# A change to a kernel

A Trainium2 kernel in Tile for eight cores. Each change is traced through the code before it is run; then its result is given, and at the end why.

## The kernel

This version passes the check below. Parts that the changes do not touch are left out, as marked.

~~~python
from concourse import bass, mybir
from concourse.libnrt import PhysicalAddress, get_dma_mask_from_physical, logical_to_physical_core_id
F32 = mybir.dt.float32
BF = mybir.dt.bfloat16
I32 = mybir.dt.int32
Alu = mybir.AluOpType
Act = mybir.ActivationFunctionType
AX = mybir.AxisListType
N = 120
def input_shard_spec():
    return {"x": (("core_a", "core_b", "hbm"), None, None)}
CHK=(15,31,47,63,79,95,103,111)
def make_ident(nc,sb):
    idf=sb.tile([128,128],F32,name="idf")
    nc.gpsimd.memset(idf[:],0.0)
    nc.gpsimd.affine_select(out=idf[:],in_=idf[:],compare_op=Alu.not_equal,fill=1.0,base=0,pattern=[[-1,128]],channel_multiplier=1)
    idb=sb.tile([128,128],BF,name="idb")
    nc.vector.tensor_copy(idb[:],idf[:])
    return idf,idb
def make_HT(nc,sb,idf):
    HT=[sb.tile([N+2,N+5],F32,name=f"HT{i}") for i in range(3)]
    for t in HT:
        nc.gpsimd.memset(t[:,N:N+2],0.0)
        nc.gpsimd.tensor_copy(t[:,N+2:N+4],idf[:N+2,N:N+2])
    nc.gpsimd.tensor_copy(HT[0][:,N:N+1],idf[:N+2,0:1])
    return HT
def setup_M(nc,sb,ps,adj,idf,idb,H0):
    a16=sb.tile([N,N],BF,name="a16")
    nc.sync.dma_start(out=a16[:],in_=adj[:,:])
    ones=sb.tile([N,1],BF,name="ones16"); nc.vector.memset(ones[:],1.0)
    onesf=sb.tile([N,1],F32,name="onesf"); nc.vector.memset(onesf[:],1.0)
    pat=ps.tile([N,N],F32,name="pa",tag="py")
    nc.tensor.matmul(pat[:],lhsT=a16[:],rhs=idb[:N,:N],start=True,stop=False)
    nc.tensor.matmul(pat[:],lhsT=idb[:N,:N],rhs=a16[:],start=False,stop=True)
    As=sb.tile([N,N],F32,name="As")
    dg=sb.tile([N,1],F32,name="dg"); rs=sb.tile([N,1],F32,name="rs")
    nc.vector.tensor_scalar(As[:],pat[:],0.5,None,op0=Alu.mult)
    nc.vector.reduce_sum(rs[:],pat[:],axis=AX.X)
    ra=sb.tile([N,1],F32,name="ra")
    nc.vector.tensor_reduce(ra[:],pat[:],axis=AX.X,op=Alu.add,apply_absolute_value=True)
    tmp=sb.tile([N,N],F32,name="tmpd")
    nc.vector.tensor_mul(tmp[:],a16[:],idf[:N,:N])
    nc.vector.reduce_sum(dg[:],tmp[:],axis=AX.X)
    deg=sb.tile([N,1],F32,name="deg")
    nc.vector.tensor_sub(deg[:],rs[:],dg[:])
    sq=sb.tile([N,1],F32,name="sqd")
    nc.scalar.activation(sq[:],deg[:],Act.Sqrt)
    y=sb.tile([N,1],F32,name="yd")
    nc.vector.reciprocal(y[:],sq[:])
    t=sb.tile([N,1],F32,name="td")
    nc.vector.tensor_scalar(t[:],y[:],y[:],deg[:],op0=Alu.mult,op1=Alu.mult)
    nc.vector.tensor_scalar(t[:],t[:],-0.5,1.5,op0=Alu.mult,op1=Alu.add)
    di=sb.tile([N,1],F32,name="di")
    nc.vector.tensor_mul(di[:],t[:],y[:])
    B=sb.tile([N,N],F32,name="Bd")
    nc.vector.tensor_scalar(B[:],As[:],di[:],None,op0=Alu.mult)
    gb=sb.tile([N,1],F32,name="gb")
    nc.vector.tensor_scalar(gb[:],ra[:],di[:],di[:],op0=Alu.mult,op1=Alu.mult)
    pt=ps.tile([N,N],F32,name="pt",tag="prr")
    nc.tensor.transpose(pt[:],B[:],idf[:N,:N])
    pg=ps.tile([N,N],F32,name="pgb",tag="pT")
    nc.tensor.matmul(pg[:],lhsT=gb[:].to_broadcast([N,N]),rhs=idf[:N,:N],start=True,stop=True)
    M0=sb.tile([N,N],F32,name="M0")
    nc.vector.tensor_scalar(M0[:],pt[:],di[:],None,op0=Alu.mult)
    nc.vector.tensor_mul(tmp[:],M0[:],M0[:])
    nc.vector.reduce_sum(rs[:],tmp[:],axis=AX.X)
    pf=ps.tile([N,1],F32,name="pf",tag="py")
    nc.tensor.matmul(pf[:],lhsT=rs[:].to_broadcast([N,N]),rhs=onesf[:],start=True,stop=True)
    nc.scalar.activation(sq[:],pf[:],Act.Sqrt,scale=1.0/N)
    bound=sb.tile([N,1],F32,name="bound"); nc.vector.reduce_max(bound[:],pg[:],axis=AX.X)
    nc.vector.reciprocal(y[:],sq[:])
    scl=sb.tile([N,1],F32,name="scl"); nc.vector.tensor_copy(scl[:],y[:])
    nc.vector.tensor_scalar(H0,M0[:],y[:],None,op0=Alu.mult)
    nc.gpsimd.tensor_scalar(bound[:],bound[:],scl[:],0.5,op0=Alu.mult,op1=Alu.mult)
    return scl,bound
def lanczos(nc,sb,ps,HT,H0,idf,fill,mid,minor,after):
    V=nc.vector
    G=64
    RNp=sb.tile([N,G+N],F32,name="RN"); Yp=sb.tile([N,G+N],F32,name="Y")
    nc.gpsimd.memset(RNp[:,0:G],0.0); nc.gpsimd.memset(Yp[:,0:G],0.0)
    RN=RNp[:,G:G+N]; Y=Yp[:,G:G+N]
    TT=[sb.tile([G+4,2*N],F32,name=f"Tt{i}") for i in range(2)]
    for t in TT: nc.gpsimd.memset(t[:],0.0)
    PH=sb.tile([N,N],F32,name="PH"); IV=sb.tile([N,N],F32,name="IV")
    WT=sb.tile([N,N+1,4],F32,name="WT"); ZT=sb.tile([N,N,4],F32,name="ZT")
    U2=sb.tile([N,N+1,2],F32,name="U2")
    E2n=sb.tile([N,N],F32,name="E2n")
    T_=dict(ZT=ZT,E2n=E2n)
    SK=sb.tile([N,N],F32,name="SK"); T_['SK']=SK; nc.gpsimd.memset(SK[:],1.0)
# ... lines 90 to 92 left out
    Hps=ps.tile([N,N],F32,name="Hps")
    nc.tensor.matmul(Hps[:],lhsT=idf[:N,:N],rhs=H0,start=True,stop=False,skip_group_check=True)
    mh=sb.tile([N,1],F32,name="mh"); nc.gpsimd.memset(mh[:],-0.5)
    C=HT[0]; nt=0; Hn=[]; pend=[]; upd=None
    for k in range(N):
        a=k%2; b=1-a
        if k+2 in CHK:
            sq=sb.tile([N,1],F32,name="sqk",bufs=2)
            nc.gpsimd.tensor_tensor(sq[:],PH[:,k:k+1],mh[:],op=Alu.pow)
        r=C[:N,N+a:N+a+1]
        py=ps.tile([N+2,1],F32,name="py")
# ... lines 104 to 107 left out
        q=ps.tile([N,5],F32,name="q",bufs=2)
        nc.tensor.matmul(q[:],lhsT=yv.to_broadcast([N+2,N]),rhs=C[:,N:N+5],start=True,stop=True)
        sl=list(fill(k,RN,PH)) if fill else []
        def slot():
            if sl: sl.pop(0)()
# ... lines 113 to 129 left out
        if k<N-1:
            ju=sb.tile([N,2],F32,name="ju",bufs=2)
            nx=Cn[:N,N+b:N+b+1]
            us,ys=U2[:,k,:],yv[:N,:]
            if k in CHK:
                u3=sb.tile([N,3],F32,name="u3",bufs=2)
# ... lines 136 to 145 left out
        if k<N-1:
            jk=sb.tile([N,4],F32,name="jk",bufs=2)
            V.tensor_tensor(U2[:,k+1,a:a+1],Cn[:N,N+a:N+a+1],WT[:,k,a:a+1],op=Alu.mult)
            slot()
            P=PH[:,k+1:k+2]
            if k in CHK:
                P=sb.tile([N,1],F32,name="Pk",bufs=2)[:]
            V.tensor_tensor_reduce(jk[:],q[:,0:4],ZT[:,k,:],op0=Alu.mult,op1=Alu.add,scale=-1.0,scalar=q[:,4:5],accum_out=P)
            if k in CHK:
                V.tensor_scalar(PH[:,k+1:k+2],P,sq[:],sq[:],op0=Alu.mult,op1=Alu.mult)
                rs=sb.tile([N,1],F32,name="rsk",bufs=2)
# ... lines 157 to 161 left out
        if k%4==3 and k<=N-6:
            pT=ps.tile([G+4,2*N],F32,name="pT")
            nc.tensor.transpose(pT[:,0:N],RNp[:,k-3:k+1+G],idf[:N,:N])
            nc.tensor.transpose(pT[:,N:2*N],Yp[:,k-3:k+1+G],idf[:N,:N])
            T=TT[k//4%2]
# ... lines 167 to 169 left out
        C=Cn
    return RN,PH,T_
K=32;HN=60
def consts(nc,sb,pid):
    c={}
    V=nc.gpsimd
    gi=sb.tile([N,K],I32,name="gi"); V.iota(gi[:],pattern=[[1,K]],base=0,channel_multiplier=K-1)
    c['g']=sb.tile([N,K],F32,name="gf"); V.tensor_copy(c['g'][:],gi[:])
    r8=sb.tile([N,8],I32,name="r8"); V.iota(r8[:],pattern=[[1,8]],base=0,channel_multiplier=0)
    rf=sb.tile([N,8],F32,name="r8f"); V.tensor_copy(rf[:],r8[:])
    rk=sb.tile([N,1],F32,name="rk"); V.tensor_copy(rk[:],rf[:,bass.ds(pid,1)])
    c['RT']=sb.tile([N,2*K+1],F32,name="RTs")
# ... lines 182 to 185 left out
    ji=sb.tile([N,1],I32,name="ji"); nc.gpsimd.iota(ji[:],pattern=[[0,1]],base=N-2,channel_multiplier=-2)
    c['j2']=sb.tile([N,1],F32,name="jf"); nc.gpsimd.tensor_copy(c['j2'][:],ji[:])
    jt=sb.tile([N,N],I32,name="jti"); nc.gpsimd.iota(jt[:],pattern=[[-2,N]],base=N-2,channel_multiplier=0)
    c['jt']=sb.tile([N,N],BF,name="jtb"); nc.gpsimd.tensor_copy(c['jt'][:],jt[:])
    bd=sb.tile([N,N],F32,name="bdf"); nc.gpsimd.memset(bd[:],0.0)
    nc.gpsimd.affine_select(out=bd[:],in_=bd[:],compare_op=Alu.not_equal,fill=1.0,base=0,pattern=[[-1,N]],channel_multiplier=1)
    nc.gpsimd.affine_select(out=bd[:],in_=bd[:],compare_op=Alu.not_equal,fill=-1.0,base=-1,pattern=[[-1,N]],channel_multiplier=1)
    c['bd']=sb.tile([N,N],BF,name="bdb"); nc.gpsimd.tensor_copy(c['bd'][:],bd[:])
    c['ones']=sb.tile([N,1],BF,name="onesb"); nc.gpsimd.memset(c['ones'][:],1.0)
    return c
def tables(nc,sb,ZT,E2n):
    D=sb.tile([N,N],F32,name="D"); [nc.scalar.copy(D[:,a:N:2],ZT[:,a:N:2,a]) for a in (0,1)]
    E=sb.tile([N,N],F32,name="E"); nc.scalar.activation(E[:,0:N-1],E2n[:,0:N-1],Act.Sqrt,scale=-1.0)
    return D,E
class Sturm:
    G=5
    def __init__(self,nc,sb,pc,c,bound,idb):
        self.nc,self.sb,self.c,self.idb=nc,sb,c,idb
        g=nc.gpsimd
        self.h=sb.tile([N,1],F32,name="h"); g.tensor_scalar(self.h[:],bound[:],2.002/(N*(K-1)),None,op0=Alu.mult)
        self.b0=sb.tile([N,1],F32,name="b0"); g.tensor_scalar(self.b0[:],bound[:],-1.001,None,op0=Alu.mult)
        self.h8=sb.tile([N,1],F32,name="h8"); g.tensor_scalar(self.h8[:],self.h[:],0.125,None,op0=Alu.mult)
        self.L=sb.tile([N,K],F32,name="L"); g.tensor_scalar(self.L[:],c['g'][:],self.h[:],self.b0[:],op0=Alu.mult,op1=Alu.add)
        self.PT=sb.tile([N,N,K],F32,name="PT"); self.S=sb.tile([N,N+1,K],BF,name="ST"); self.X=sb.tile([N,N,K],BF,name="XT")
        g.memset(self.PT[:,0,:],1.0); g.memset(self.S[:,0,:],1.0)
        self.pc=pc
        self.prev=None; self.cur=self.PT[:,0,:]
    def row(self,i):
        return self.PT[:,i,:] if i<N else self.c['RT'][:,K:2*K]
    def step(self,i,ZT,E2n,SK,chk):
        V=self.nc.vector; sb=self.sb
        d=ZT[:,i,i%2:i%2+1]; out=self.row(i+1); cur,prev=self.cur,self.prev
        self.prev,self.cur=cur,out
        if i==0:
            return [lambda: V.tensor_scalar(out,self.L[:],d,None,op0=Alu.subtract)]
        a=sb.tile([N,K],F32,name="at",bufs=2)
        def first():
            V.scalar_tensor_tensor(a[:],self.L[:],d,cur,op0=Alu.subtract,op1=Alu.mult)
            if chk: V.tensor_scalar(E2n[:,i-1:i],E2n[:,i-1:i],SK[:,i-1:i],SK[:,i-1:i],op0=Alu.mult,op1=Alu.mult)
        def second():
            V.scalar_tensor_tensor(out,prev,E2n[:,i-1:i],a[:],op0=Alu.mult,op1=Alu.add)
        return [first,second]
    def rescale(self):
        nc,sb=self.nc,self.sb; g=nc.gpsimd
        u=sb.tile([N,K],F32,name="ru",bufs=2); v=sb.tile([N,K],F32,name="rv",bufs=2)
        nc.scalar.activation(u[:],self.cur,Act.Abs); nc.scalar.activation(v[:],self.prev,Act.Abs)
        g.tensor_tensor(u[:],u[:],v[:],op=Alu.add)
        r=sb.tile([N,K],F32,name="rr",bufs=2)
        def inv(): nc.vector.reciprocal(r[:],u[:])
        def scale():
            a=sb.tile([N,K],F32,name="ra",bufs=2); b=sb.tile([N,K],F32,name="rb",bufs=2)
            nc.vector.tensor_tensor(a[:],self.cur,r[:],op=Alu.mult); nc.vector.tensor_tensor(b[:],self.prev,r[:],op=Alu.mult)
            self.cur,self.prev=a[:],b[:]
        return inv,scale
    def sign(self,a,b):
        if b==N+1:
            self.nc.scalar.activation(self.S[:,N,:],self.row(N),Act.Sign); b=N
        if a<b: self.nc.scalar.activation(self.S[:,a:b,:],self.PT[:,a:b,:],Act.Sign)
    def prod(self,a,b,e):
        e.tensor_tensor(self.X[:,a:b,:],self.S[:,a:b,:],self.S[:,a+1:b+1,:],op=Alu.mult)
    def count(self,a,b):
        self.nc.tensor.matmul(self.pc[:,0:(b-a)*K],lhsT=self.idb[:N,:N],rhs=self.X[:,a:b,:].rearrange("p a k -> p (a k)"),start=a==0,stop=b==N)
    def end(self):
        nc=self.nc
        nc.vector.reduce_sum(self.c['RT'][:,0:K],self.pc[:].rearrange("p (a k) -> p k a",k=K),axis=AX.X)
def eigvals(nc,sb,ps,c,st,between,swap):
    RT=c['RT']; h8,b0=st.h8,st.b0
    c0=sb.tile([N,N],BF,name="c0"); nc.vector.tensor_tensor(c0[:],RT[:,0:1].to_broadcast([N,N]),c['jt'][:],op=Alu.is_le)
    po=ps.tile([N,N],F32,name="poh",tag="py")
    nc.tensor.matmul(po[:],lhsT=c['bd'][:],rhs=c0[:],start=True,stop=True)
    oh=sb.tile([N,N],F32,name="ohs"); nc.vector.tensor_copy(oh[:],po[:])
    pr_=ps.tile([N,2*K+1],F32,name="prow",tag="py")
    nc.tensor.matmul(pr_[:],lhsT=oh[:],rhs=RT[:],start=True,stop=True)
    MY=c['MY']
    ci=sb.tile([N,K],F32,name="cin"); nc.vector.tensor_scalar(ci[:],pr_[:,0:K],c['j2'][:],None,op0=Alu.is_le)
    d=sb.tile([N,K-1],F32,name="cd"); nc.vector.tensor_tensor(d[:],ci[:,0:K-1],ci[:,1:K],op=Alu.subtract)
    ct=sb.tile([N,1],F32,name="ctn"); nc.vector.reduce_sum(ct[:],ci[:],axis=AX.X)
    jd=sb.tile([N,2,K-1],F32,name="jd")
    for e in range(2):
        nc.vector.tensor_tensor_reduce(jd[:,e,:],d[:],pr_[:,K+e:2*K-1+e],op0=Alu.mult,op1=Alu.add,scale=1.0,scalar=0.0,accum_out=MY[:,1+e:2+e])
    nc.vector.scalar_tensor_tensor(MY[:,0:1],ct[:],8.0,pr_[:,2*K:2*K+1],op0=Alu.mult,op1=Alu.add)
    EV=swap(MY)
    between()
    gx=sb.tile([N,1],F32,name="gx"); nc.vector.tensor_reduce(gx[:],EV[:,:,0],axis=AX.X,op=Alu.max)
    gn=sb.tile([N,1],F32,name="gn"); nc.vector.tensor_reduce(gn[:],EV[:,:,0],axis=AX.X,op=Alu.min)
    m=sb.tile([N,2,8],F32,name="evm")
    nc.vector.scalar_tensor_tensor(m[:,0,:],EV[:,:,0],gx[:],EV[:,:,1],op0=Alu.is_equal,op1=Alu.mult)
    nc.vector.scalar_tensor_tensor(m[:,1,:],EV[:,:,0],gn[:],EV[:,:,2],op0=Alu.is_equal,op1=Alu.mult)
    f=sb.tile([N,2],F32,name="evf"); nc.vector.tensor_reduce(f[:],m[:],axis=AX.X,op=Alu.add,apply_absolute_value=True)
    s=sb.tile([N,1],F32,name="evs"); nc.vector.scalar_tensor_tensor(s[:],f[:,0:1],1e-37,f[:,1:2],op0=Alu.add,op1=Alu.add)
    nc.vector.reciprocal(s[:],s[:])
    nc.vector.scalar_tensor_tensor(s[:],f[:,0:1],s[:],gx[:],op0=Alu.mult,op1=Alu.add)
    lam=sb.tile([N,1],F32,name="lam")
    nc.vector.tensor_scalar(lam[:],s[:],h8[:],b0[:],op0=Alu.mult,op1=Alu.add)
    return lam
NS=8;SL=15
class LuSigns:
    def __init__(self,nc,sb,ps,idf,DELB,n=60):
        self.a=(nc,sb,ps,DELB,n); self.j=0
        self.PF=sb.tile([N,n],F32,name="luPT"); nc.gpsimd.tensor_copy(self.PF[:],idf[:N,:n]); self.PT=self.PF[:n,:]
    def solve(self,RN,PH):
        nc,sb,ps,DELB,n=self.a; PT=self.PT; j=self.j
        sq=sb.tile([N,1],F32,name="lusq",bufs=2); nc.scalar.activation(sq[:],PH[:,j:j+1],Act.Sqrt)
        q=sb.tile([N,1],F32,name="luq",bufs=2); nc.gpsimd.tensor_tensor(q[:],RN[:,j:j+1],sq[:],op=Alu.mult)
        y=ps.tile([N,n],F32,name="luy",tag="lu")
        nc.tensor.matmul(y[:,j:n],lhsT=q[:].to_broadcast([N,N]),rhs=self.PF[:,j:n],start=True,stop=True)
        self.y=y
    def update(self):
        for f in self.parts(): f()
    def parts(self):
        nc,sb,ps,DELB,n=self.a; PT=self.PT; j=self.j; self.j+=1; y=self.y
        s2=sb.tile([N,1],F32,name="lus2",bufs=2)
        pv=sb.tile([n,1],F32,name="lupv",bufs=2)
        def first():
            nc.vector.tensor_scalar(s2[:],y[:,j:j+1],0.0,2.0,op0=Alu.is_ge,op1=Alu.mult)
            if j in (14,29,59):
                d=(14,29,59).index(j)
                nc.gpsimd.tensor_scalar(DELB[:,d:d+1],s2[:],-1.0,1.0,op0=Alu.mult,op1=Alu.add)
        def second():
            nc.vector.scalar_tensor_tensor(pv[:],s2[:n,:],-1.0,y[:n,j:j+1],op0=Alu.add,op1=Alu.add)
        def third():
            ys=sb.tile([n,n],F32,name="luys",bufs=2); nc.scalar.copy(ys[:,j+1:n],y[:n,j+1:n])
            rp=sb.tile([n,1],F32,name="lurp",bufs=2); nc.vector.reciprocal(rp[:],pv[:])
            l=sb.tile([n,1],F32,name="lul",bufs=2); nc.gpsimd.tensor_tensor(l[:],PT[:,j:j+1],rp[:],op=Alu.mult)
            u=sb.tile([n,n],F32,name="luu",bufs=2); nc.gpsimd.tensor_tensor(u[:,j+1:n],ys[:,j+1:n],l[:].to_broadcast([n,n-1-j]),op=Alu.mult)
            nc.gpsimd.tensor_tensor(PT[:,j+1:n],PT[:,j+1:n],u[:,j+1:n],op=Alu.subtract)
        return [first] if j==n-1 else [first,second,third]
def xconsts(nc,sb):
    c={}
    ii=sb.tile([N,N],I32,name="xii"); nc.gpsimd.iota(ii[:],pattern=[[1,N]],base=0,channel_multiplier=0)
    c['i']=sb.tile([N,N],F32,name="xif"); nc.gpsimd.tensor_copy(c['i'][:],ii[:])
    c['bw']=sb.tile([N,3,NS],F32,name="xbw"); nc.gpsimd.memset(c['bw'][:],0.0)
    nc.gpsimd.memset(c['bw'][:,0,0:4],1.0)
    for a in (0,1,4,5): nc.gpsimd.memset(c['bw'][:,1,a:a+1],1.0)
    for a in (0,2,4,6): nc.gpsimd.memset(c['bw'][:,2,a:a+1],1.0)
    return c
CUT=[[60]*8,[30,30,30,30,90,90,90,90],[15,15,45,45,75,75,105,105]]
def vprep(nc,sb,E2n,E):
    V=nc.vector; G_=nc.gpsimd; A=nc.scalar
    p={}
    rE=sb.tile([N,N+1],F32,name="rE"); p['rE']=rE
    G_.memset(rE[:],1.0)
    V.reciprocal(rE[:,1:N],E[:,0:N-1])
    Ep=sb.tile([N,N+1],F32,name="Ep"); G_.memset(Ep[:],0.0); A.copy(Ep[:,1:N],E[:,0:N-1])
    CM=sb.tile([N,2,N],F32,name="CM"); p['CM']=CM
    G_.tensor_tensor(CM[:,0,:],Ep[:,0:N],rE[:,1:N+1],op=Alu.mult)
    G_.tensor_tensor(CM[:,1,:],Ep[:,N:0:-1],rE[:,N-1::-1],op=Alu.mult)
    FB=sb.tile([N,2,2,NS,SL+2],F32,name="FBw"); p['FB']=FB
    G_.memset(FB[:,:,0,:,0:1],0.0); G_.memset(FB[:,:,0,:,1:2],1.0)
    G_.memset(FB[:,:,1,:,0:1],1.0); G_.memset(FB[:,:,1,:,1:2],0.0)
    e2s=sb.tile([N,3,NS],F32,name="e2s")
    for L in range(3):
        q=0
        while q<NS:
            w_=1
            while q+w_<NS and CUT[L][q+w_]==CUT[L][q]: w_+=1
            m=CUT[L][q]; G_.tensor_copy(e2s[:,L,q:q+w_],E2n[:,m-1:m].to_broadcast([N,w_])); q+=w_
    p['e2s']=e2s
    XX=sb.tile([N,2,NS,2,4],F32,name="XX"); LL=sb.tile([N,2,NS,4],F32,name="LL"); p['XX']=XX; p['LL']=LL
    G_.memset(LL[:],0.0); G_.memset(XX[:],1.0); G_.memset(XX[:,:,0,0,:],0.0)
    return p
def vectors(nc,sb,ps,xc,D,vp,lam,DELB,scl,idf,early):
    V=nc.vector; G_=nc.gpsimd; A=nc.scalar
    tt=lambda o,a,b,op,e=V: e.tensor_tensor(o,a,b,op=op)
    rE,CM,FB,XX,LL=(vp[n] for n in ('rE','CM','FB','XX','LL'))
    ld=sb.tile([N,N],F32,name="xld"); V.tensor_scalar(ld[:],D[:],-1.0,lam[:],op0=Alu.mult,op1=Alu.add)
    CA=sb.tile([N,2,N],F32,name="CA")
    tt(CA[:,0,:],ld[:],rE[:,1:N+1],Alu.mult); tt(CA[:,1,:],ld[:,N-1::-1],rE[:,N-1::-1],Alu.mult)
    lE=sb.tile([N,3,NS],F32,name="lE"); A.activation(lE[:],vp['e2s'][:],Act.Ln,scale=-2.0)
    def co(Tb,t,d):
        return Tb[:,d,:].rearrange("p (s t) -> p s t",t=SL)[:,:,t].unsqueeze(1).to_broadcast([N,2,NS])
    for t in range(SL):
        a=[sb.tile([N,2,NS],F32,name=f"xa{d}",bufs=2) for d in range(2)]; m=[sb.tile([N,2,NS],F32,name=f"xm{d}",bufs=2) for d in range(2)]
# ... lines 359 to 363 left out
    for s in range(1,NS):
        n=nlev(s); c=s-1
        u=[sb.tile([N,2,2,4],F32,name=f"su{r}",bufs=2) for r in range(2)]
        for so in range(2):
            tt(u[so][:,:,:,0:n],XX[:,:,c,1-so,0:n].unsqueeze(2).to_broadcast([N,2,2,n]),FB[:,:,so,c,SL:SL+2].unsqueeze(3).to_broadcast([N,2,2,n]),Alu.mult)
        o=sb.tile([N,2,2,4],F32,name="so",bufs=2); tt(o[:,:,:,0:n],u[0][:,:,:,0:n],u[1][:,:,:,0:n],Alu.add)
        q=sb.tile([N,2,4],F32,name="sq",bufs=2); q2=sb.tile([N,2,4],F32,name="sr",bufs=2); lg=sb.tile([N,2,4],F32,name="sl",bufs=2)
# ... lines 371 to 376 left out
    P=sb.tile([N,2,NS,SL],F32,name="Pv"); Q=sb.tile([N,2,NS,SL],F32,name="Qv")
# ... lines 378 to 381 left out
    ab=sb.tile([N,2,N],F32,name="abv"); Pf=P[:].rearrange("p d s t -> p d (s t)")
    V.scalar_tensor_tensor(ab[:],Pf,-1.0,Pf,op0=Alu.mult,op1=Alu.max)
    V.tensor_scalar(ab[:],ab[:],1e-18,1e18,op0=Alu.max,op1=Alu.min)
    l=sb.tile([N,2,N],F32,name="lnv"); A.activation(l[:],ab[:],Act.Ln)
    LS=sb.tile([N,NS],F32,name="LS"); tt(LS[:],LL[:,0,:,0],LL[:,1,NS-1::-1,0],Alu.add)
    w=sb.tile([N,N],F32,name="wsel"); tt(w[:],l[:,0,:],l[:,1,N-1::-1],Alu.add)
    w3=w[:].rearrange("p (s t) -> p s t",t=SL); tt(w3,w3,LS[:].unsqueeze(2).to_broadcast([N,NS,SL]),Alu.add)
    wm=sb.tile([N,1],F32,name="wmax"); V.reduce_max(wm[:],w[:],axis=AX.X)
    oh=sb.tile([N,2,N],F32,name="oh")
    V.tensor_scalar(oh[:,0,:],w[:],wm[:],None,op0=Alu.is_ge); V.tensor_scalar(oh[:,1,:],w[:,N-1::-1],wm[:],None,op0=Alu.is_ge)
    oh4=oh[:].rearrange("p d (s t) -> p d s t",t=SL)
    T0=sb.tile([N,2,NS,SL],F32,name="wk0"); T1=sb.tile([N,2,NS,SL],F32,name="wk1")
    tt(T1[:],FB[:,:,1,:,1:SL+1],oh4,Alu.mult,G_)
    OH2=sb.tile([N,2,NS],F32,name="OHs"); V.reduce_sum(OH2[:],oh4,axis=AX.X)
    tt(T0[:],FB[:,:,0,:,1:SL+1],oh4,Alu.mult)
    kt=sb.tile([N,N],F32,name="kt")
    tt(kt[:],oh[:,0,:],xc['i'][:],Alu.mult,G_)
    t2=sb.tile([N,2,8,NS],F32,name="xk2")
    tt(t2[:],XX[:].rearrange("p d s r l -> p d (r l) s"),OH2[:].unsqueeze(2).to_broadcast([N,2,8,NS]),Alu.mult)
    t3=sb.tile([N,2,4,NS],F32,name="lk3"); tt(t3[:],LL[:].rearrange("p d s l -> p d l s"),OH2[:].unsqueeze(2).to_broadcast([N,2,4,NS]),Alu.mult)
    fk=sb.tile([N,2,2],F32,name="fk")
    V.reduce_sum(fk[:,0,:],T0[:].rearrange("p d s t -> p d (s t)"),axis=AX.X)
    xk=sb.tile([N,2,2,4],F32,name="xkk"); V.reduce_sum(xk[:].rearrange("p d r l -> p d (r l)"),t2[:],axis=AX.X)
    lk=sb.tile([N,2,4],F32,name="lkk"); V.reduce_sum(lk[:],t3[:],axis=AX.X)
    V.reduce_sum(fk[:,1,:],T1[:].rearrange("p d s t -> p d (s t)"),axis=AX.X)
    va=sb.tile([N,2,4],F32,name="vka"); vk=sb.tile([N,2,4],F32,name="vk")
# ... lines 408 to 410 left out
    ex=sb.tile([N,2,NS],F32,name="exv"); tt(ex[:],LL[:,:,:,0],lk[:,:,0:1].to_broadcast([N,2,NS]),Alu.subtract)
    V.tensor_scalar(ex[:],ex[:],30.0,None,op0=Alu.min)
    A.activation(ex[:],ex[:],Act.Exp)
    rv=sb.tile([N,2],F32,name="rvv"); V.reciprocal(rv[:],vk[:,:,0])
    ey=sb.tile([N,2,NS],F32,name="eyv"); tt(ey[:],ex[:],rv[:].unsqueeze(2).to_broadcast([N,2,NS]),Alu.mult)
    zp=sb.tile([N,2,NS,SL],F32,name="zp"); tt(zp[:],P[:],ey[:].unsqueeze(3).to_broadcast([N,2,NS,SL]),Alu.mult)
    kx=sb.tile([N,1],F32,name="kx"); V.reduce_sum(kx[:],kt[:],axis=AX.X)
    le=sb.tile([N,N],F32,name="le"); V.tensor_scalar(le[:],xc['i'][:],kx[:],None,op0=Alu.is_le)
    zq=zp[:].rearrange("p d s t -> p d (s t)")
    z=sb.tile([N,N],F32,name="z"); t=sb.tile([N,N],F32,name="zt")
    zb=zq[:,1,N-1::-1]
    tt(t[:],zq[:,0,:],zb,Alu.subtract); tt(t[:],t[:],le[:],Alu.mult); tt(z[:],t[:],zb,Alu.add)
    sq=sb.tile([N,N],F32,name="zsq"); ssq=sb.tile([N,1],F32,name="ssq")
    tt(sq[:],z[:],z[:],Alu.mult); V.reduce_sum(ssq[:],sq[:],axis=AX.X)
    sg=sb.tile([N,2,4],F32,name="sgk"); V.tensor_scalar(sg[:],vk[:],0.0,2.0,op0=Alu.is_ge,op1=Alu.mult); V.tensor_scalar(sg[:],sg[:],-1.0,None,op0=Alu.add)
    av=sb.tile([N,2,4],F32,name="avk"); V.scalar_tensor_tensor(av[:],vk[:],-1.0,vk[:],op0=Alu.mult,op1=Alu.max); V.tensor_scalar(av[:],av[:],1e-18,1e18,op0=Alu.max,op1=Alu.min)
    ll=sb.tile([N,2,4],F32,name="llk"); A.activation(ll[:],av[:],Act.Ln); tt(ll[:],ll[:],lk[:],Alu.add)
    OH=OH2[:,0,:]
    V8=sb.tile([N,3,NS],F32,name="V8"); U8=sb.tile([N,3,NS],F32,name="U8")
    vb=sb.tile([N,NS,4],F32,name="vvb"); vf=sb.tile([N,NS,4],F32,name="vvf")
# ... lines 431 to 442 left out
    def selk(a,nm):
        t=sb.tile([N,3,NS],F32,name="sk"+nm); tt(t[:],a,OH.unsqueeze(1).to_broadcast([N,3,NS]),Alu.mult)
        o=sb.tile([N,3],F32,name="so_"+nm); V.reduce_sum(o[:],t[:],axis=AX.X); return o
    v=selk(V8[:],"v"); le_=selk(lE[:],"e"); bw=selk(xc['bw'][:],"w")
    def mix(b,f,nm):
        d=sb.tile([N,3],F32,name="mx"+nm); tt(d[:],b,f,Alu.subtract); tt(d[:],d[:],bw[:],Alu.mult); tt(d[:],d[:],f,Alu.add); return d
    sgk=mix(sg[:,1,0:3],sg[:,0,0:3],"s"); lnk=mix(ll[:,1,1:4],ll[:,0,1:4],"l")
    sv=sb.tile([N,4],F32,name="sv")
# ... lines 451 to 453 left out
    lss=sb.tile([N,1],F32,name="lss"); A.activation(lss[:],ssq[:],Act.Ln)
    lmn=ps.tile([N,1],F32,name="lmn",tag="pg")
    nc.tensor.matmul(lmn[:],lhsT=lam[:].to_broadcast([N,N]),rhs=idf[:N,N-1:N],start=True,stop=True)
    tl=sb.tile([N,1],F32,name="tl"); tt(tl[:],scl[:],lmn[:],Alu.subtract)
    A.activation(tl[:],tl[:],Act.Ln,scale=8.0*2.0**-24)
    V.scalar_tensor_tensor(tl[:],lss[:],0.5,tl[:],op0=Alu.mult,op1=Alu.add)
    df=sb.tile([N,3],F32,name="df"); V.scalar_tensor_tensor(df[:],le_[:],0.5,lnk[:],op0=Alu.mult,op1=Alu.subtract)
    V.tensor_scalar(df[:],df[:],tl[:],None,op0=Alu.is_le)
    sig=sv[:,3:4]
    for L in (2,1,0):
        d=sb.tile([N,1],F32,name=f"sg{L}"); tt(d[:],sig,sv[:,L:L+1],Alu.subtract)
        V.scalar_tensor_tensor(d[:],d[:],df[:,L:L+1],sv[:,L:L+1],op0=Alu.mult,op1=Alu.add); sig=d[:]
    rn=sb.tile([N,1],F32,name="rn"); A.activation(rn[:],ssq[:],Act.Sqrt); V.reciprocal(rn[:],rn[:])
    V.tensor_mul(rn[:],rn[:],sig)
    ST=sb.tile([N,N],F32,name="STv"); V.tensor_scalar(ST[:],z[:],rn[:],None,op0=Alu.mult)
    return ST,df,sv
D=1024;HID=128;M=512
PB={'f':2,'t':2,'a':2,'y':2}
def weights(nc,sb,ps,ins,idf,idb):
    w={}
    p=lambda n: ins['L0_gnn_'+n]
    w['W1']=sb.tile([128,8,HID],BF,name="W1"); nc.sync.dma_start(out=w['W1'][:],in_=p('W1')[:,:].rearrange("(c p) h -> p c h",p=128))
    w['W2']=sb.tile([HID,D],BF,name="W2"); nc.sync.dma_start(out=w['W2'][:],in_=p('W2')[:,:])
    b2=sb.tile([N,D],BF,name="b2"); nc.sync.dma_start(out=b2[:],in_=p('b2')[:].unsqueeze(0).to_broadcast([N,D])); w['b2']=b2
    col=sb.tile([128,8],BF,name="wcol")
    nc.gpsimd.memset(col[:],0.0)
    for i,n in enumerate(('b1','wo_b','bn_mean','bn_var','bn_gamma','bn_beta')):
        t=p(n); k=t.shape[0]
        nc.sync.dma_start(out=col[0:k,i:i+1],in_=t[:].unsqueeze(1))
    cf=sb.tile([128,8],F32,name="wcolf"); nc.gpsimd.tensor_copy(cf[:],col[:])
    w['b1']=cf[:,0:1]
    for n in ('g','ph','th'):
        a=sb.tile([128,122],BF,name="wa"+n); nc.gpsimd.memset(a[:],0.0)
        nc.sync.dma_start(out=a[:,0:N],in_=p(n+'_w')[:,:]); nc.sync.dma_start(out=a[:,N:N+1],in_=p(n+'_b')[:].unsqueeze(1))
        if n=='th': w['th']=a; continue
        pt=ps.tile([122,128],BF,name="pwt",tag="plu"); nc.tensor.transpose(pt[:],a[:],idb[:])
        o=sb.tile([122,128],BF,name="wT"+n); nc.vector.tensor_copy(o[:],pt[:]); w[n]=o
    wo=sb.tile([N,HID],BF,name="wo"); nc.sync.dma_start(out=wo[:],in_=p('wo_w')[:,:])
    s=sb.tile([N,4],F32,name="bns")
    nc.vector.tensor_scalar(s[:,0:1],cf[:N,3:4],1e-5,None,op0=Alu.add)
    nc.scalar.activation(s[:,1:2],s[:,0:1],Act.Sqrt)
    nc.vector.reciprocal(s[:,0:1],s[:,1:2])
    nc.vector.tensor_mul(s[:,1:2],s[:,0:1],cf[:N,4:5])
    nc.vector.tensor_sub(s[:,2:3],cf[:N,1:2],cf[:N,2:3])
    nc.vector.scalar_tensor_tensor(s[:,3:4],s[:,2:3],s[:,1:2],cf[:N,5:6],op0=Alu.mult,op1=Alu.add)
    w['wos']=sb.tile([N,HID],F32,name="wos"); nc.vector.tensor_scalar(w['wos'][:],wo[:],s[:,1:2],None,op0=Alu.mult)
    w['ic']=sb.tile([N,N+1],F32,name="ic"); nc.vector.tensor_copy(w['ic'][:,0:N],idf[:N,0:N]); nc.vector.tensor_copy(w['ic'][:,N:N+1],s[:,3:4])
    return w
def uweights(nc,sb,ps,w,U,UT,idf):
    w['U']=sb.tile([N,N],BF,name="Ub"); nc.vector.tensor_copy(w['U'][:],U[:])
    iut=sb.tile([N,N],F32,name="iut"); nc.vector.tensor_add(iut[:],UT[:],idf[:N,:N])
    pa=ps.tile([N+1,N],F32,name="piu",tag="a"); nc.tensor.matmul(pa[:],lhsT=w['ic'][:],rhs=iut[:],start=True,stop=True)
    w['IUT']=sb.tile([N+1,N],BF,name="IUT"); nc.vector.tensor_copy(w['IUT'][:],pa[:])
    pb=ps.tile([HID,N],F32,name="pwo",tag="a"); nc.tensor.matmul(pb[:],lhsT=w['wos'][:],rhs=iut[:],start=True,stop=True)
    w['WOT']=sb.tile([HID,N],BF,name="WOT"); nc.vector.tensor_copy(w['WOT'][:],pb[:])
class Pre:
    def __init__(self,nc,sb,x,xs,gate):
        self.a=(nc,sb,x,xs,gate)
        self.h=[sb.tile([128,D],BF,name=f"lnh{i}") for i in range(3)]
        for h in self.h: gate(nc.gpsimd.memset(h[96:128,:],0.0))
        self.st={}
    def load(self,b):
        nc,sb,x,xs,gate=self.a
        nc.sync.dma_start(out=xs[:,b,:],in_=x[b,:,:])
        self.st[b]=sb.tile([N,10],F32,name="lnst",bufs=4)
    def sums(self,b,i):
        nc,sb,x,xs,gate=self.a
        st=self.st[b]; c=512*i
        junk=sb.tile([N,512],BF,name="lnj",bufs=2)
        gate(nc.scalar.activation(junk[:],xs[:,b,c:c+512],Act.Copy,accum_out=st[:,8*i:8*i+1]))
        junk=sb.tile([N,512],BF,name="lnj",bufs=2)
        gate(nc.scalar.activation(junk[:],xs[:,b,c:c+512],Act.Square,accum_out=st[:,8*i+1:8*i+2]))
    def stats(self,b):
        nc,sb,x,xs,gate=self.a
        st=self.st[b]; g=nc.gpsimd
        g.tensor_tensor(st[:,0:2],st[:,0:2],st[:,8:10],op=Alu.add)
        g.tensor_scalar(st[:,2:3],st[:,0:1],-1.0/D,None,op0=Alu.mult)
        g.tensor_tensor(st[:,3:4],st[:,2:3],st[:,2:3],op=Alu.mult)
        g.tensor_scalar(st[:,4:5],st[:,1:2],1.0/D,1e-5,op0=Alu.mult,op1=Alu.add)
        g.tensor_tensor(st[:,4:5],st[:,4:5],st[:,3:4],op=Alu.subtract)
        nc.scalar.activation(st[:,5:6],st[:,4:5],Act.Sqrt)
    def inv(self,b):
        nc,sb,x,xs,gate=self.a
        st=self.st[b]
        nc.vector.reciprocal(st[:,6:7],st[:,5:6])
        nc.gpsimd.tensor_tensor(st[:,7:8],st[:,2:3],st[:,6:7],op=Alu.mult)
    def relu(self,b):
        nc,sb,x,xs,gate=self.a
        st=self.st.pop(b); h=self.h[b%3]
        for c in (0,512): gate(nc.scalar.activation(h[0:N,c:c+512],xs[:,b,c:c+512],Act.Relu,bias=st[:,7:8],scale=st[:,6:7]))
        hT=sb.tile([128,8,128],BF,name="hT",bufs=3)
        nc.sync.dma_start_transpose(out=hT[:],in_=h[:])
        return hT
def pre_proj(nc,ps,w,hT,hw):
    box=[]
    def half(a):
        if a==0: box.append(ps.tile([N,HID],F32,name="phw",tag="plu"))
        ph=box[0]
        for c in range(a,a+4): nc.tensor.matmul(ph[:],lhsT=hT[:,c,0:N],rhs=w['W1'][:,c,:],start=c==0,stop=c==7)
        if a==4: nc.scalar.copy(hw,ph[:])
    return [lambda: half(0),lambda: half(4)]
class Post:
    def __init__(self,nc,sb,ps,w,idf,idb,nbuf=4):
        self.a=(nc,sb,ps,w,idf,idb); self.nbuf=nbuf
        self.X=[];self.K=[];self.G=[]
        for i in range(nbuf):
            X=sb.tile([122,D],BF,name=f"Xa{i}"); nc.gpsimd.memset(X[:],1.0); self.X.append(X)
            K=sb.tile([122,M],BF,name=f"Ka{i}"); nc.gpsimd.memset(K[:],-1.0); self.K.append(K)
            G=sb.tile([128,4,N+1],BF,name=f"Ga{i}"); nc.gpsimd.memset(G[:],1.0); self.G.append(G)
    def bufs(self,b):
        return (q[b%self.nbuf] for q in (self.X,self.K,self.G))
    def h1(self,b,hw):
        nc,sb,ps,w,idf,idb=self.a
        p1=ps.tile([HID,N],F32,name="ph1",tag="a"); nc.tensor.matmul(p1[:],lhsT=hw,rhs=w['U'][:],start=True,stop=True)
        self.H=sb.tile([HID,N],BF,name="h1T",bufs=2); nc.scalar.activation(self.H[:],p1[:],Act.Relu,bias=w['b1'])
        self.xr=sb.tile([N,D],BF,name="Xraw",bufs=2)
    def x(self,b,c):
        nc,sb,ps,w,idf,idb=self.a
        X,K,G=self.bufs(b)
        px=ps.tile([N,512],F32,name="px",tag="a")
        nc.tensor.matmul(px[:],lhsT=self.H[:],rhs=w['W2'][:,c:c+512],start=True,stop=True)
        if b==0:
            nc.vector.tensor_tensor(X[:N,c:c+512],px[:],w['b2'][:,c:c+512],op=Alu.add)
            return
        nc.scalar.copy(self.xr[:,c:c+512],px[:])
        nc.gpsimd.tensor_tensor(X[:N,c:c+512],self.xr[:,c:c+512],w['b2'][:,c:c+512],op=Alu.add)
    def conv(self,b,n,c):
        nc,sb,ps,w,idf,idb=self.a
        X,K,G=self.bufs(b)
        if c==0: self.pool[n]=sb.tile([128,M],BF,name="po"+n,bufs=2)
        pp=ps.tile([128,512],F32,name="pp",tag="a")
        nc.tensor.matmul(pp[:],lhsT=w[n][:N+1,:],rhs=X[:N+1,c:c+512],start=True,stop=True)
        nc.vector.reduce_max(self.pool[n][:,c//2:c//2+256],pp[:].rearrange("p (m t) -> p m t",t=2),axis=AX.X)
    def k(self,b):
        nc,sb,ps,w,idf,idb=self.a
        X,K,G=self.bufs(b)
        pk=ps.tile([N+1,M],F32,name="pk",tag="a"); nc.tensor.matmul(pk[:],lhsT=w['th'][:,0:N+1],rhs=self.pool['ph'][:],start=True,stop=True)
        nc.scalar.copy(K[:N+1,:],pk[:])
    def gw(self,b):
        nc,sb,ps,w,idf,idb=self.a
        X,K,G=self.bufs(b)
        pg=ps.tile([128,4,N],F32,name="pgw",tag="a")
        for c in range(4): nc.tensor.matmul(pg[:,c,:],lhsT=self.pool['g'][:,c*128:(c+1)*128],rhs=w['WOT'][:],start=True,stop=True)
        nc.scalar.copy(G[:,:,0:N],pg[:])
    def f(self,b,c):
        nc,sb,ps,w,idf,idb=self.a
        X,K,G=self.bufs(b)
        if c==0: self.mx=sb.tile([128,8],F32,name="mx",bufs=2)
        pf=ps.tile([128,M],F32,name="pf",tag="f")
        nc.tensor.matmul(pf[:],lhsT=X[:N+1,c*128:(c+1)*128],rhs=K[:N+1,:],start=True,stop=True)
        nc.vector.reduce_max(self.mx[:,c:c+1],pf[:],axis=AX.X)
    def mxt(self,b):
        nc,sb,ps,w,idf,idb=self.a
        X,K,G=self.bufs(b)
        pm=ps.tile([8,128],F32,name="pm",tag="f"); nc.tensor.transpose(pm[:],self.mx[:],idf[:])
        mr=sb.tile([8,128],BF,name="mr",bufs=2); nc.vector.tensor_copy(mr[:],pm[:])
        nc.sync.dma_start(out=X[N+1:N+2,:],in_=mr[:])
        return mr
    def t(self,b,k):
        nc,sb,ps,w,idf,idb=self.a
        X,K,G=self.bufs(b)
        i,c=512*(k//4),k%4
        if k==0: self.P[b]=sb.tile([128,4,D],BF,name="P",bufs=2)
        pf=ps.tile([128,512],F32,name="pft",tag="t")
        nc.tensor.matmul(pf[:],lhsT=K[:,c*128:(c+1)*128],rhs=X[:,i:i+512],start=True,stop=True)
        nc.scalar.activation(self.P[b][:,c,i:i+512],pf[:],Act.Exp)
    def y(self,b,hf,js=(0,1,2,3)):
        nc,sb,ps,w,idf,idb=self.a;V=nc.vector
        X,K,G=self.bufs(b);P=self.P[b]
        if hf==0 and 0 in js:
            self.Yn=sb.tile([128,8,N],BF,name="Yn",bufs=2); self.rd=sb.tile([128,8],F32,name="rd",bufs=2)
            self.o32=sb.tile([N,D],F32,name="o32",bufs=2); self.o=sb.tile([N,D],BF,name="ob",bufs=3)
        if 0 in js: self.py=ps.tile([128,4,N+1],F32,name="pyy",tag="y")
        py=self.py
# ... lines 628 to 634 left out
    def out(self,b,c,xs):
        nc,sb,ps,w,idf,idb=self.a
        X,K,G=self.bufs(b)
        po=ps.tile([N,512],F32,name="pout",tag="y")
# ... lines 639 to 641 left out
        if b>=self.nb-2:
            if c==0: self.oh=[sb.tile([N,512],BF,name=f"oh{h}",bufs=2) for h in range(2)]
# ... lines 644 to 647 left out
    def run(self,nb,xs,hw,store,gather):
        self.pool={}; self.P={}; self.nb=nb
        def h1(b):
            if b<nb: self.h1(b,hw[:,b,:])
        def x(b,c):
            if b<nb: self.x(b,c)
# ... lines 654 to 656 left out
        for b in range(nb+1):
            F=b<nb; B=b>=1; H=b+1<nb
# ... lines 659 to 689 left out
def chip_of(arm):
    me = arm.logical % 8
    node = arm.node_id_4 & 1
    phys = [logical_to_physical_core_id(arm.logical - me + r, node, trn_type="TRN2") for r in range(8)]
    assert phys[me] == arm.pa.phys
    return me, phys
def kernel(tc, ins, outs):
# ... lines 697 to 701 left out
    NL = nb - 3
    land = nc.dram_tensor("land", [7, NL, N, D], BF)
    def depend(one, other, reason):
        kind = mybir.DependencyClass.NoSync if one.ins.engine == other.ins.engine else mybir.DependencyClass.Sync
        info = mybir.DependencyInfo(kind, mybir.DependencyReason.DATA)
        tc.add_manual_dep(one.ins, other.ins.name, info, reason=reason)
    def early(other):
        depend(nc.vector.engine_nop(), other, "wait ahead of the recurrence")
    with tc.sbuf_pool(name="main", bufs=1) as mb:
        idf, idb = make_ident(nc, mb)
        xs = mb.tile([N, nb, D], BF, name="xs")
        hw = mb.tile([N, nb, HID], BF, name="hw")
        Us = mb.tile([N, N], F32, name="Us")
        UTs = mb.tile([N, N], F32, name="UTs")
        with tc.sbuf_pool(name="prep", bufs=1) as sp, tc.psum_pool(name="pps", bufs=1) as pp, tc.sbuf_pool(name="sb0", bufs=1) as sb0:
            xc = xconsts(nc, sb0)
            with tc.sbuf_pool(name="sbe", bufs=1) as sb:
                c = consts(nc, sb, pid)
                c['MY'] = sb0.tile([N, 3], F32, name='MY')
                EV = sb0.tile([N, 8, 3], F32, name='EV')
                with tc.psum_pool(name="ps", bufs=1) as ps:
                    HT = make_HT(nc, sb0, idf)
                    H0 = HT[0][:N, 0:N]
                    scl, bound = setup_M(nc, sb0, ps, ins["adj"], idf, idb, H0)
                    w = weights(nc, mb, pp, ins, idf, idb)
                    todo = []
                    pre = []
                    last = []
                    def gate(one):
                        depend(one, last[-1], "long work between the chain's")
                    def after(k, upd):
                        last.append(upd)
                        if k == 0:
                            pre.append(Pre(nc, sp, x, xs, gate))
                        if k % 2 == 0:
                            return
                        b, p = divmod(k // 2, 3)
                        if p < 2 and b < nb:
                            if p == 0:
                                pre[0].load(b)
                            pre[0].sums(b, p)
                        elif p == 2:
                            if b < nb:
                                pre[0].stats(b)
                            if 1 <= b <= nb:
                                todo.append((k + 10, pre_proj(nc, pp, w, pre[0].relu(b - 1), hw[:, b - 1, :])))
                    DELB = sb0.tile([N, 3], F32, name="DELB")
                    lu = LuSigns(nc, sb0, pp, idf, DELB)
                    st = Sturm(nc, sb, ps.tile([N, 5 * K], F32, name="pc", tag="prr"), c, bound, idb)
                    def minors(k, T):
                        i = k - 1
                        if i < 0:
                            return []
                        if i % 30 == 5 and i > 30:
                            scales[1]()
                        do = st.step(i, T["ZT"], T["E2n"], T["SK"], i - 1 in CHK)
                        if i % 30 == 3 and i > 30:
                            do.append(scales[0])
                        if i % 5 == 2 and i > 6:
                            do.append(lambda: st.prod(i - 7, i - 2, nc.vector))
                        return do
                    def signs(k):
                        i = k - 1
                        if i < 0:
                            return
                        if i in (30, 60, 90):
                            scales[:] = st.rescale()
                        if i % 5 == 4:
                            st.sign(i - 3, i + 2)
                        if i % 5 == 4 and i > 8:
                            st.count(i - 9, i - 4)
                    scales = []
                    def mid(k, RN, PH):
                        if k >= 4 and k % 2 == 0:
                            lu.solve(RN, PH)
                    def fill(k, RN, PH):
                        late = []
                        signs(k - 1)
                        if k >= 4 and k % 2 == 0:
                            late += lu.parts()
                        if k % 6 == 1 and 0 <= k // 6 - 1 < nb:
                            late.append(lambda: pre[0].inv(k // 6 - 1))
                        behind = sum(1 for t in todo if t[0] + 8 <= k)
                        if (k % 4 == 2 or k % 4 == 1 and behind) and todo and todo[0][0] <= k:
                            todo[0][1].pop(0)()
                            if not todo[0][1]:
                                todo.pop(0)
                        return late
                    with tc.manual_schedule(engines={mybir.EngineType.PE, mybir.EngineType.DVE}):
                        RN, PH, T = lanczos(nc, sb0, ps, HT, H0, idf, fill, mid, minors, after)
                    assert not todo
                    while lu.j < 60:
                        lu.solve(RN, PH)
                        lu.update()
                    with tc.collective(replica_groups=[list(range(8))], shared_outs=[EV[:]], sems=1) as cc:
                        def swap(my):
                            n = cc.remote_dma_broadcast_einops(EV[:], my[:], remote_sem=cc.sems[0], repeat="R p f -> S p R f")
                            cc.wait_inc(cc.sems[0], n, acquire=[EV[:]])
                            return EV
                        vp = {}
                        def between():
                            Dd, E = tables(nc, sb0, T["ZT"], T["E2n"])
                            vp.update(vprep(nc, sb0, T["E2n"], E), D=Dd)
                        with tc.manual_schedule(engines={mybir.EngineType.Pool, mybir.EngineType.DVE}):
                            for part in st.step(N - 1, T["ZT"], T["E2n"], T["SK"], N - 2 in CHK):
                                part()
                            st.sign(N - 4, N + 1)
                            st.prod(N - 5, N, nc.vector)
                            st.count(N - 10, N - 5)
                            st.count(N - 5, N)
                            st.end()
                            lam0 = eigvals(nc, sb, ps, c, st, between, swap)
                    lam = sb0.tile([N, 1], F32, name="lamk")
                    nc.vector.tensor_copy(lam[:], lam0[:])
            with tc.sbuf_pool(name="sb2", bufs=1) as sb, tc.psum_pool(name="ps3", bufs=1) as ps:
                ST, df, sv = vectors(nc, sb, ps, xc, vp['D'], vp, lam, DELB, scl, idf, early)
                rs = sb.tile([N, N], F32, name="rsQ")
                nc.scalar.activation(rs[:], PH[:], Act.Sqrt)
                Q = sb.tile([N, N], F32, name="Qn")
                nc.vector.tensor_mul(Q[:], RN, rs[:])
                ptq = ps.tile([N, N], F32, name="ptq")
                nc.tensor.transpose(ptq[:], Q[:], idf[:N, :N])
                QT = sb.tile([N, N], F32, name="QT")
                nc.vector.tensor_copy(QT[:], ptq[:])
                pts = ps.tile([N, N], F32, name="pts")
                nc.tensor.transpose(pts[:], ST[:], idf[:N, :N])
                S = sb.tile([N, N], F32, name="Ss")
                nc.vector.tensor_copy(S[:], pts[:])
                pu = ps.tile([N, N], F32, name="pu")
                nc.tensor.matmul(pu[:], lhsT=QT[:], rhs=S[:], start=True, stop=True)
                nc.vector.tensor_copy(Us[:], pu[:])
                pu2 = ps.tile([N, N], F32, name="pu2")
                nc.tensor.matmul(pu2[:], lhsT=S[:], rhs=QT[:], start=True, stop=True)
                nc.vector.tensor_copy(UTs[:], pu2[:])
        with tc.sbuf_pool(name="post", bufs=1) as sb, tc.psum_pool(name="psb", bufs=1) as ps_:
            near = {b: sb.tile([N, 7, D], BF, name=f"near{b}") for b in range(NL, nb - 2)}
            half = [sb.tile([N, 7, D // 2], BF, name=f"half{h}") for h in range(4)]
            class Banks:
                def tile(self, shape, dt, name, tag, bufs=None):
                    return ps_.tile(shape, dt, name=name, tag=tag, bufs=PB[tag])
# ... lines 842 to 844 left out
            with tc.collective(replica_groups=[list(range(8))], shared_outs=[land[:, :, :, :]] + [t[:] for t in (*near.values(), *half)], sems=nb + 2) as cc:
                tick = sb.tile([1, 1], BF, name="tick")
                dst = out[nb:, :, :].rearrange("(r b) n d -> r b n d", r=7)
                def arms(send=None, take=()):
                    for arm in tc.SwitchCoreId([mybir.EngineType.Pool], n=256):
# ... lines 850 to 858 left out
                        if me == 0:
                            if send is not None and send[2] == 0:
                                cc.wait_entry_barrier(synchronizes=[land[:, :, :, :]])
                            for s, part, to in take:
                                n = sum(bin(q).count("1") for q in masks[1:])
                                cc.wait_inc(cc.sems[s], n, acquire=[part])
                                nc.gpsimd.dma_start(out=to, in_=part)
                def taking(b):
                    if b < NL:
                        part = land[:, b : b + 1, :, :]
                        return [(b, part, dst[:, b : b + 1, :, :])]
                    to = dst[:, b, :, :].rearrange("r n d -> n r d")
                    if b < nb - 2:
                        return [(b, near[b][:], to)]
                    e = 2 * (b - nb + 2)
                    return [(nb - 2 + e + h, half[e + h][:], to[:, :, h * 512 : h * 512 + 512]) for h in range(2)]
                def store(b, o, c=None):
                    if c is None:
                        nc.sync.dma_start(out=out[b, :, :], in_=o[:])
                        arms((lambda r: land[r, b, :, :] if b < NL else near[b][:, r, :], o[:], b))
                    else:
                        h = c // 512
                        e = 2 * (b - nb + 2) + h
                        nc.sync.dma_start(out=out[b, :, c : c + 512], in_=o[h][:])
                        arms((lambda r: half[e][:, r, :], o[h][:], nb - 2 + e))
                def gather(b, mr):
                    if mr is not None:
                        nc.gpsimd.tensor_copy(tick[:], mr[0:1, 0:1])
                    if b >= 2:
                        arms(take=taking(b - 2))
# ... lines 889 to 892 left out
~~~

## The check

Each version is built for the chip and then run in the instruction-level simulator with its race detector on. The run must end, and the outputs must be finite and agree with the reference within bounds. A version can fail by a data race, a semaphore race, a deadlock, NaN or inf, wrong values, a read of memory that it has not written, or a refusal by the build. The simulator fills memory that was never written with NaN and refuses most reads of bytes that still belong to an earlier tile. Tile gives a tile its slot at its first write; tiles of one tag take their slots in the order in which the code first writes them, while other ready work may be reordered; a deadlock over slots is found when the kernel is built. The race detector takes semaphore waits and drains, with what follows from them, as order. Queue order serves between TensorE's matmuls and transposes, except in the row-tile case below; on another engine it does not order a compute instruction's write after an earlier compute instruction's read, whatever the distance. It also counts as data races, when nothing orders them, two engines on one PSUM bank and 32-partition quadrant, reads included; two matmuls from different row tiles of one tiling mode into one bank and quadrant; and two Pool instructions in which different Q7 cores both read or both write the same 16 partitions, the cores being counted from each operand's start partition. A wait on an engine's compute instruction covers its earlier compute instructions. Most reads of SBUF or PSUM bytes last written under another tensor's name are refused, padding included.

## Change 1, to the kernel above

~~~diff
--- before.py
+++ after.py
@@ -1,3 +1,4 @@
+from contextlib import ExitStack
 from concourse import bass, mybir
 from concourse.libnrt import PhysicalAddress, get_dma_mask_from_physical, logical_to_physical_core_id
 F32 = mybir.dt.float32
@@ -507,9 +508,9 @@
     pb=ps.tile([HID,N],F32,name="pwo",tag="a"); nc.tensor.matmul(pb[:],lhsT=w['wos'][:],rhs=iut[:],start=True,stop=True)
     w['WOT']=sb.tile([HID,N],BF,name="WOT"); nc.vector.tensor_copy(w['WOT'][:],pb[:])
 class Pre:
-    def __init__(self,nc,sb,x,xs,gate):
+    def __init__(self,nc,sb,x,xs,hs,gate):
         self.a=(nc,sb,x,xs,gate)
-        self.h=[sb.tile([128,D],BF,name=f"lnh{i}") for i in range(3)]
+        self.h=hs
         for h in self.h: gate(nc.gpsimd.memset(h[96:128,:],0.0))
         self.st={}
     def load(self,b):
@@ -724,6 +725,7 @@
                     H0 = HT[0][:N, 0:N]
                     scl, bound = setup_M(nc, sb0, ps, ins["adj"], idf, idb, H0)
                     w = weights(nc, mb, pp, ins, idf, idb)
+                    hs = [sp.tile([128, D], BF, name=f"lnh{i}") for i in range(3)]
                     todo = []
                     pre = []
                     last = []
@@ -732,7 +734,7 @@
                     def after(k, upd):
                         last.append(upd)
                         if k == 0:
-                            pre.append(Pre(nc, sp, x, xs, gate))
+                            pre.append(Pre(nc, sp, x, xs, hs, gate))
                         if k % 2 == 0:
                             return
                         b, p = divmod(k // 2, 3)
@@ -772,12 +774,12 @@
                             st.count(i - 9, i - 4)
                     scales = []
                     def mid(k, RN, PH):
-                        if k >= 4 and k % 2 == 0:
+                        if k >= 2 and k % 2 == 0:
                             lu.solve(RN, PH)
                     def fill(k, RN, PH):
                         late = []
                         signs(k - 1)
-                        if k >= 4 and k % 2 == 0:
+                        if k >= 2 and k % 2 == 0:
                             late += lu.parts()
                         if k % 6 == 1 and 0 <= k // 6 - 1 < nb:
                             late.append(lambda: pre[0].inv(k // 6 - 1))
@@ -790,27 +792,35 @@
                     with tc.manual_schedule(engines={mybir.EngineType.PE, mybir.EngineType.DVE}):
                         RN, PH, T = lanczos(nc, sb0, ps, HT, H0, idf, fill, mid, minors, after)
                     assert not todo
-                    while lu.j < 60:
-                        lu.solve(RN, PH)
-                        lu.update()
-                    with tc.collective(replica_groups=[list(range(8))], shared_outs=[EV[:]], sems=1) as cc:
-                        def swap(my):
-                            n = cc.remote_dma_broadcast_einops(EV[:], my[:], remote_sem=cc.sems[0], repeat="R p f -> S p R f")
-                            cc.wait_inc(cc.sems[0], n, acquire=[EV[:]])
-                            return EV
-                        vp = {}
-                        def between():
-                            Dd, E = tables(nc, sb0, T["ZT"], T["E2n"])
-                            vp.update(vprep(nc, sb0, T["E2n"], E), D=Dd)
-                        with tc.manual_schedule(engines={mybir.EngineType.Pool, mybir.EngineType.DVE}):
-                            for part in st.step(N - 1, T["ZT"], T["E2n"], T["SK"], N - 2 in CHK):
-                                part()
-                            st.sign(N - 4, N + 1)
-                            st.prod(N - 5, N, nc.vector)
-                            st.count(N - 10, N - 5)
-                            st.count(N - 5, N)
-                            st.end()
-                            lam0 = eigvals(nc, sb, ps, c, st, between, swap)
+                    meet = ExitStack()
+                    cc = meet.enter_context(tc.collective(replica_groups=[list(range(8))], shared_outs=[EV[:]], sems=1))
+                    for one in cc.barrier_signals:
+                        tc.add_manual_dep(
+                            one, last[-1].ins.name,
+                            mybir.DependencyInfo(mybir.DependencyClass.Sync, mybir.DependencyReason.DATA),
+                            reason="behind the chain",
+                        )
+                    def swap(my):
+                        n = cc.remote_dma_broadcast_einops(EV[:], my[:], remote_sem=cc.sems[0], repeat="R p f -> S p R f")
+                        cc.wait_inc(cc.sems[0], n, acquire=[EV[:]])
+                        return EV
+                    vp = {}
+                    def between():
+                        Dd, E = tables(nc, sb0, T["ZT"], T["E2n"])
+                        while lu.j < 60:
+                            lu.solve(RN, PH)
+                            lu.update()
+                        vp.update(vprep(nc, sb0, T["E2n"], E), D=Dd)
+                    with tc.manual_schedule(engines={mybir.EngineType.Pool, mybir.EngineType.DVE}):
+                        for part in st.step(N - 1, T["ZT"], T["E2n"], T["SK"], N - 2 in CHK):
+                            part()
+                        st.sign(N - 4, N + 1)
+                        st.prod(N - 5, N, nc.vector)
+                        st.count(N - 10, N - 5)
+                        st.count(N - 5, N)
+                        st.end()
+                        lam0 = eigvals(nc, sb, ps, c, st, between, swap)
+                    meet.close()
                     lam = sb0.tile([N, 1], F32, name="lamk")
                     nc.vector.tensor_copy(lam[:], lam0[:])
             with tc.sbuf_pool(name="sb2", bufs=1) as sb, tc.psum_pool(name="ps3", bufs=1) as ps:
~~~

### Trace

1. The hunks, in order.
 - Import: `ExitStack` from `contextlib`.
 - `Pre.__init__`: takes `hs`, sets `self.h=hs`. The tiles `lnh0..2` keep shape [128,1024] BF and pool `sp`.
 - Kernel body: `hs` is created after `weights`, ahead of the chain, and passed in `after` at k==0.
 - `mid` and `fill`: the LU guard goes from `k >= 4` to `k >= 2`. This touches `luq`, `lusq`, `lus2`, `lupv`, PSUM tag `lu`, and the column index j of `RN` and `PH`.
 - The LU remainder moves from ahead of the collective into `between()`, inside the manual schedule of Pool and DVE.
 - The collective over `EV` is entered by `meet.enter_context` and left by `meet.close()`. Its `barrier_signals` get Sync dependencies on `last[-1]`.

2. `hs`. Is a buffer read before it is written, or is its slot taken too early? `tile()` gives no slot; the first write does, and that is still `gate(nc.gpsimd.memset(h[96:128,:],0.0))` at k=0. Rows 0..119 come from `relu` through `h[0:N,c:c+512]`, and rows 120..127 from the memset. `dma_start_transpose(out=hT[:],in_=h[:])` reads all 128 rows after both. Names, count and pool are the same, so no space is added. The change moves only Python object creation.

3. LU trip counts. Even k from 2 to 118 gives 59 calls, j=0..58. The old guard gave 58 calls, j=0..57. The loop `while lu.j < 60` therefore now runs once, at j=59, where it used to run for 58 and 59. At j=58 `third` uses columns 59:60, a width of one, with `l[:].to_broadcast([n,1])`. At j=59 the list is `[first]`, so no empty slice appears. The DELB steps are j=14, 29 and 59: the first two fall at k=30 and k=60, the last in `between`. All three columns are written.

4. Is `self.y` set before `parts()` at k=2? `parts` reads `y=self.y` at once. In the old code the first call of either was at k=4, under the same guard. A `fill` ahead of `mid` in an iteration would have raised there, so `mid` comes first within an iteration. The call of `mid` is in a left-out line; the guard on k inside `mid` itself fits an unconditional call.

5. Are RN[:,0] and PH[:,0] written by k=2? PH[:,k+1] is written in iteration k (`accum_out=P`, or the CHK scale). At k=2 columns 1 and 2 have their producers in iterations 0 and 1. Column 0 has none in the printed loop; its write is in a left-out line. The transpose at k=3 takes `RNp[:,k-3:k+1+G]`, whose last column is RN[:,3], so an iteration writes its own column of RN before it ends. Column 0 thus belongs to iteration 0, two iterations before the new first read. For later trips j=(k-2)/2: k=4 reads column 1, k=16 reads 7, k=118 reads 58. Each lies at least two behind k.

6. Could the checkpoint rescale alter a column after LU took it? At k in CHK, `PH[:,k+1:k+2]` is the column scaled, k+1 ≥ 16, while j at k=16 is 7. `E2n` and `SK` are not read by LU. Column values do not depend on when LU reads them, so the signs in DELB are the same numbers.

7. The extra LU step inside the chain at k=2. PE and DVE run in written order there. `solve` is ACT Sqrt, Pool multiply, PE matmul into tag `lu`; `parts` then runs on DVE, ACT and Pool. The inputs come from iterations before k=2, so no step waits for something written later. Tag `lu` is one bank in `pp` with one slot. The y of k=4 needs the y of k=2 released, whose last readers are `first`, `second` and the `ys` copy of `third`, all queued as fillers of k=2. Three fillers are also what k=4 carried in the old code, and neither the `inv` filler (odd k) nor a `todo` entry joins them at k=2. No slot cycle appears.

8. The LU step in `between`. Names: `RN`, `PH` and `lu` are locals of the kernel, captured by the closure, and bound before `eigvals` calls it. Does the order on Pool and DVE close a cycle? Written order is MY on DVE, `swap(MY)`, the copies of `tables` on ACT, then Sqrt (ACT), q (Pool), matmul (PE), s2 (DVE), DELB (Pool), then `vprep`, then the EV reductions. If the Pool queue holds the EV wait, q sits behind it. That wait needs every core's MY. MY needs `st.end`, the counts and the `eigvals` matmuls, none of which reads q, s2 or DELB. DVE meets s2 only after it has written MY. Every edge points from earlier code to later code.

9. Legality and neighbours of that step. s2 reads y from PSUM on DVE, with one tensor input. Pool touches only `luq`, `lusq` and DELB in SBUF, all starting at partition 0, so each Q7 core stays on its own partitions. y(59) takes its bank after the readers of y(58), all traced inside `lanczos`. The Trainium skill requires different engines to be kept apart by bank and quadrant; y has its bank alone, and PE write and DVE read are tied by data. `vectors` reads DELB after the write, through an `sb0` tile, which outlives `sbe`.

10. The ExitStack. The `with` and `meet.close()` bracket the same manual schedule and `eigvals`; the close falls after the manual block and before `lam`. `swap` uses `cc` while it is open. One semaphore is still used, `cc.sems[0]`, with a single `wait_inc` of the n returned by the send.

11. Direction of the new dependencies. `gate` uses `depend(one, last[-1], …)`, which calls `add_manual_dep(one.ins, other.ins.name, …)`: the first argument waits on the second. The new loop gives `one` and `last[-1].ins.name`, so a signal waits for the chain's last update. `last` was filled by `after`. Whether the elements of `barrier_signals` are bare instructions is not shown by the printed code.

12. Can delayed signals deadlock the cores? A peer cannot pass its entry wait until every core has finished its chain. The chain needs no peer: the earlier lines hold no remote send for it. The danger would be the entry wait placed on Pool ahead of Pool work the chain needs, such as `Alu.pow` at a checkpoint. The remote send reads MY, which is written on DVE after `st.end`, after the chain, and the Pool block is in written order with the send first. Whether a detached entry wait could be hoisted above it depends on the builder; no printed line places one there. Ready signals from a finished chain are also no new increment on `cc.sems[0]`, so the wait on `cc.sems[0]` cannot be met by them.

13. Weighing. The riskiest new read is that of column 0 by LU at k=2, closed by the column order of the k=3 transpose and the PH writes, with PH[:,0] resting on a left-out line. The riskiest new order is the signals behind the chain, closed by the send's need of MY. The LU remainder in `between` feeds only DELB, read much later. No certain fault was found; what remains is the element type of `barrier_signals` and the placing of the entry wait. The forecast is a pass.

Verdict before the run: it passes the check (chance of passing: 83 in 100).

### Result

The version passed the check.

## Why change 1 passed

A near version failed with a data race:

~~~text
   bass_rust.RaceCondition: Serialization hazard on a cycle of SEngines: remote DMAs cross links from each SEngine to the next, all can be in flight at once, and on at least one SEngine one of them (A) ends, writing SBUF while a crossbar transpose of its destination core can be in flight, and the next (B) starts while a transpose of its sender can. Only the links on the cycle are listed, as kind (chip's routing id, SEngine)>(chip's routing id, SEngine).
   core 3 > core 0: I-4820 (complete once core 0's semaphore $101 >= 4) over Rmtv (0, 3)>(0, 2); A: transpose I-2537 (complete once core 0's semaphore $123 >= 96)
[cut]
~~~

From that version to this one (the hunks that bear on the fault; 2 others are left out):

~~~diff
--- before.py
+++ after.py
@@ -726,8 +726,5 @@
                     scl, bound = setup_M(nc, sb0, ps, ins["adj"], idf, idb, H0)
                     w = weights(nc, mb, pp, ins, idf, idb)
-                    meet = ExitStack()
-                    cc = meet.enter_context(tc.collective(replica_groups=[list(range(8))], shared_outs=[EV[:]], sems=1))
                     hs = [sp.tile([128, D], BF, name=f"lnh{i}") for i in range(3)]
-                    cc.wait_entry_barrier(synchronizes=[h[:] for h in hs])
                     todo = []
                     pre = []
@@ -796,7 +793,12 @@
                         RN, PH, T = lanczos(nc, sb0, ps, HT, H0, idf, fill, mid, minors, after)
                     assert not todo
-                    while lu.j < 60:
-                        lu.solve(RN, PH)
-                        lu.update()
+                    meet = ExitStack()
+                    cc = meet.enter_context(tc.collective(replica_groups=[list(range(8))], shared_outs=[EV[:]], sems=1))
+                    for one in cc.barrier_signals:
+                        tc.add_manual_dep(
+                            one, last[-1].ins.name,
+                            mybir.DependencyInfo(mybir.DependencyClass.Sync, mybir.DependencyReason.DATA),
+                            reason="behind the chain",
+                        )
                     def swap(my):
                         n = cc.remote_dma_broadcast_einops(EV[:], my[:], remote_sem=cc.sems[0], repeat="R p f -> S p R f")
~~~

The easiest place to break was the crossbar transposes of the chain, `nc.sync.dma_start_transpose(out=hT[:],in_=h[:])`, beside the remote writes of the `EV` exchange. By the Trainium skill's page "Debugging Trainium Hangs", remote writes that close a cycle of SEngines must not be in flight with transposes.

The near version met the entry barrier before the chain, with `cc.wait_entry_barrier(synchronizes=[h[:] for h in hs])`. That held the transposes behind the peers' ready signals, but every core had then signalled ahead of its chain, so those signals held back no later broadcast. A core that finished early could broadcast into `EV` on a core still transposing. The message reports such an overlap: `core 3 > core 0: I-4820`, with transpose `I-2537` on core 0. It does not name the line of `I-4820`; the printed hunks change the remote traffic of the `EV` collective alone, and this version no longer has the hazard.

This version opens the collective after the chain and ties every one of `cc.barrier_signals` to `last[-1].ins.name`. No core signals before its own last update, so no peer's broadcast starts until all chains are done. The signals, remote writes themselves, are held as well. `assert not todo` shows every projection that reads `hT` was issued by then. That the last update covers all of those matmuls is not shown, since the lines around `upd` are left out.

A simulator pass settles nothing about the chip.

The trace in hindsight. The forecast was right, but its reasons missed the main risk: transposes beside remote writes are never weighed. Step 11 has the dependency that holds the signals, and its direction; step 12 tests it for deadlock, not against the transposes. The kernel before the change passed without that dependency, with the collective after the chain, so the place alone served there; the runs shown do not tell whether this version needs the dependency.

One false step. Step 9: "Pool touches only `luq`, `lusq` and DELB". Pool also reads `RN[:,j:j+1]` in `solve` and `s2` in `first`; they start at partition 0 too, so its conclusion stands.

The pass settles the doubts about the elements of `barrier_signals` and the entry wait's place, for this build. By the settled facts `wait_inc` holds no engine by default, so the conditional in step 8 about a Pool queue holding that wait does not arise. Steps 4 and 5 rested on left-out lines for the call of `mid` and for column 0 of `PH`.

To carry over. When a collective or its ready signals move around work that contains crossbar transposes, check that each core's signals come after its own last transpose; a barrier met before that work does not keep a fast peer's later broadcast out of it.
